# A change to a kernel

A Trainium2 kernel in raw Bass. Each change is traced through the code before it is run; then its result is given, and at the end why.

## The inputs

From the reference program:

~~~python
kernel_name = 'mk_gnn_resnorm_d2_gnn_r64_2a4d6d'
~~~

The reference program's inputs, by name, type and shape:

~~~text
x: float32 [512, 512]
src: int32 [16384]
dst: int32 [16384]
edge_attr_8: float32 [16384, 8]
edge_type_2: int32 [16384]
L0_gnn_Wq: float32 [512, 512]
L0_gnn_bq: float32 [512]
L0_gnn_Wk: float32 [512, 512]
L0_gnn_bk: float32 [512]
L0_gnn_Wv: float32 [512, 512]
L0_gnn_bv: float32 [512]
L0_gnn_Wo: float32 [512, 512]
L0_gnn_bo: float32 [512]
L0_gnn_ln1_g: float32 [512]
L0_gnn_ln1_b: float32 [512]
L0_gnn_ln2_g: float32 [512]
L0_gnn_ln2_b: float32 [512]
L0_gnn_W1: float32 [512, 1024]
L0_gnn_b1: float32 [1024]
L0_gnn_W2: float32 [1024, 512]
L0_gnn_b2: float32 [512]
L1_gnn_basis1: float32 [30, 512, 512]
L1_gnn_att1: float32 [2, 30]
L1_gnn_gate_w1: float32 [2, 512, 1]
L1_gnn_root1: float32 [512, 512]
L1_gnn_bias1: float32 [512]
L1_gnn_basis2: float32 [30, 512, 512]
L1_gnn_att2: float32 [2, 30]
L1_gnn_gate_w2: float32 [2, 512, 1]
L1_gnn_root2: float32 [512, 512]
L1_gnn_bias2: float32 [512]
~~~

## The kernel

This version passes the check below. Parts that the changes do not touch are left out, as marked.

~~~python
from contextlib import ExitStack
import concourse.bass as bass
from concourse import mybir
F32, BF16, F16 = mybir.dt.float32, mybir.dt.bfloat16, mybir.dt.float16
I32, U32 = mybir.dt.int32, mybir.dt.uint32
ALU = mybir.AluOpType
ACT = mybir.ActivationFunctionType
AX = mybir.AxisListType.X
RMAX = bass.bass_isa.ReduceOp.max
P = 128
N = 512
C = 512
# ... lines 13 to 20 stand in the diff
EC = EDGES // P
# ... lines 22 to 32 stand in the diff
RHS_W = UW * BIN
GROUPS = 4
BP = GROUPS * BASES
TILE_ROWS = 4
TILES = C // GROUPS // TILE_ROWS
RING = 4
NO_EDGE = 2.0 ** 100
# ... lines 40 to 46 stand in the diff
    return start, end - step + 1, step
def build(nc, x, src, dst, etype, attr, cols, rows, wq, wk, wv, wo, w1, w2, basis, att, gates, roots, out):
    edge_rows = nc.dram_tensor("edge_rows", (NS * P, FIELDS), F32).ap()
    w_rows = nc.dram_tensor("w_rows", (2, TYPES * GROUPS, P, C), F32).ap()
    ctx = ExitStack()
    with ctx:
        def sb(name, shape, dt=F32):
            return ctx.enter_context(nc.sbuf_tensor(name, shape, dt))
        def sem(name):
            return ctx.enter_context(nc.semaphore(name))
        dense = sb("dense", [P, NC * NM * N])
        mats = dense[:, :].rearrange("p (c a r) -> p c a r", c=NC, a=NM)
        qk = sb("qk", [P, 2 * H * N])
        q_t = qk[:, 0:H * N].rearrange("p (h n) -> p h n", h=H)
        k_t, heads_t = (qk[:, a * N:(a + NC) * N].rearrange("p (c n) -> p c n", c=NC) for a in (H, H + NC))
        v1 = sb("v1", [P, NC, H // 2, 3, D])
        x0 = sb("x0", [P, NC, C])
        ring = sb("ring", [P, RING, TILE_ROWS * C])
        wrows = sb("wrows", [P, 2, 2, C])
        pool_mem = sb("pool_mem", [P, 7200])
# ... lines 67 to 80 stand in the diff
        colv = sb("colv", [P, 4 * 6 + 8])
        bq_scaled = sb("bq_scaled", [P, NC])
        stats = sb("stats", [P, NC, 6])
        mv = sb("mv", [P, NC, 2])
        rstd = sb("rstd", [P, NC])
# ... lines 86 to 92 stand in the diff
            for s in shape:
                n *= s
            size = n * (2 if dt in (BF16, F16) else 4) // 4
            v = base[:, start:start + size]
            v = v if dt == F32 else v.bitcast(dt)
            if len(shape) == 2:
                v = v.rearrange("p (a b) -> p a b", a=shape[0])
# ... lines 100 to 111 stand in the diff
        attr_sb, at = carve(pool_mem, at, [EC, H])
# ... lines 113 to 143 stand in the diff
        none_t, none = probs, ring[:, 3, :].rearrange("p (c n) -> p c n", c=NC)
        row4 = wrows[:, :, :, :].rearrange("p a b n -> p (a b) n")
        wo_sb = ring[:, 0, :].rearrange("p (c n) -> p c n", c=NC)
        w1_sb = ring[:, 1:3, :].rearrange("p a n -> p (a n)").rearrange("p (c n) -> p c n", c=NC)
        w2_sb, root_a, w_a = mats[:, :, 0:2], mats[:, :, 2], mats[:, :, 3:5]
        w_b, root_b = mats[:, :, 5:7], mats[:, :, 7]
        z2, z2_t, x1 = q_t[:, 0:4], q_t[:, 4:8], k_t
        h1_t = exps[:, :, :, :].rearrange("p a c n -> p (a c) n")
        msgs, (junk, at) = exps, carve(pool_mem, H * N, [2, N])
# ... lines 153 to 177 stand in the diff
        score_mm, max_ready, exp_done = sem("score_mm"), sem("max_ready"), sem("exp_done")
        exp_mm, prob_done, value_mm, head_done = (sem(n) for n in (
            "exp_mm", "prob_done", "value_mm", "head_done"))
        late_in, wo_in, w1_in, w2_in = sem("late_in"), sem("wo_in"), sem("w1_in"), sem("w2_in")
        wa_in, wb_in = sem("wa_in"), sem("wb_in")
        x1_mm, gates_in = sem("x1_mm"), sem("gates_in")
        z2_ready, z2_mm, z2_ev = sem("z2_ready"), sem("z2_mm"), sem("z2_ev")
        h1_mm, h1_ev, x2_mm = sem("h1_mm"), sem("h1_ev"), sem("x2_mm")
        y_ready, y_mm, y_ev = sem("y_ready"), sem("y_mm"), sem("y_ev")
        gate_ready, gate_ev = sem("gate_ready"), sem("gate_ev")
# ... lines 188 to 198 stand in the diff
            for layer in range(2):
                rows_of = basis[layer].rearrange("b (g i) o -> (b g) (i o)", g=GROUPS)
                to = w_rows[layer].rearrange("g (m j) o -> g m j o", j=TILE_ROWS)
                def load_tiles(m):
                    for k in range(RING):
                        sp.wait_ge(basis_mm, m + (layer * TILES + k + 1))
                        sp.dma_start(ring[0:BP, k, :], rows_of[:, bass.ds((m + k) * (TILE_ROWS * C), TILE_ROWS * C)])\
                          .then_inc(basis_in[k], 16)
                def store_rows(m):
                    for half in range(2):
                        sp.wait_ge(basis_ev, m + (layer * TILES + 2 * half + 2 + EV0))
                        for j in range(TILE_ROWS):
                            sp.dma_start(to[:, bass.ds(m + 2 * half, 2), j, :],
                                         wrows[32 * j:32 * j + TYPES * GROUPS, half, :, :]).then_inc(w_out[half], 16)
# ... lines 213 to 226 left out
            for layer, (w_to, root_to, w_done) in enumerate(((w_a, root_a, wa_in), (w_b, root_b, wb_in))):
                sp.wait_ge(prob_done, (5, 8)[layer] * NC)
                for c in range(NC):
                    sp.dma_start(w_to[:, c], w_rows[layer].rearrange("(t c) p n -> p c t n", t=TYPES)[:, c]).then_inc(w_done, 16)
                sp.dma_start(root_to, roots[layer].rearrange("(c p) n -> p c n", p=P)).then_inc(w_done, 16)
            sp.wait_ge(head_done, H)
            sp.dma_start(gate_rows, gates.unsqueeze(0).to_broadcast([P, 2 * TYPES, C])).then_inc(gates_in, 16)
            for c in range(NC):
                sp.wait_ge(out_ready, c + 1)
                sp.dma_start(out[c * P:(c + 1) * P, :], g1_out[:, c, :]).then_inc(out_done, 16)
            sp.wait_ge(out_done, 16 * NC)
        @block.gpsimd
        def _(pool):
            pool.iota(iota_bin[:, :], [[1, NBIN]], base=0, channel_multiplier=0,
# ... lines 241 to 247 stand in the diff
                               pattern=[[-1, P]], channel_multiplier=1).then_inc(consts, 1)
# ... lines 249 to 271 stand in the diff
                pool.tensor_copy(stage_idx[:, half, :], edge_idx[:, bass.ds(j, 8)]).then_inc(staged, 1)
                pool.tensor_copy(stage_row[:, half, :, :], fields[:, bass.ds(j, 8), :]).then_inc(staged, 1)
                pool.wait_ge(staged, n)
                pool.sem_inc(stage_go, 1)
                for k in range(8):
                    pool.indirect_dma_start(
                        out=edge_rows, out_offset=bass.IndirectOffsetOnAxis(ap=stage_idx[:, half, k:k + 1], axis=0),
# ... lines 279 to 303 stand in the diff
            act.sem_inc(basis_ev, EV0)
            def roots_of_variance(n):
                for c in range(NC):
                    act.wait_ge(var_ready, NC * n + c + 1)
                    act.activation(rstd[:, c:c + 1], rstd[:, c:c + 1], ACT.Sqrt).then_inc(std_ready, 1)
            def basis_rows(half, n, turn):
                if turn is not None:
                    act.wait_ge(w_out[half], turn)
# ... lines 312 to 317 stand in the diff
            for c in range(NC):
                act.activation(z_t[:, c, :], ps[:, c, :], ACT.Identity, scale=colv[:, c:c + 1],
# ... lines 320 to 345 stand in the diff
            for k in range(STEPS):
                h, r = divmod(k, NC)
                act.wait_ge(max_ready, k + 1)
                if h >= 2:
                    act.wait_ge(exp_mm, NC * (h - 1))
                act.activation(exps[:, h % 2, r, :], ps[:, r, :], ACT.Exp, scale=-1.0,
                               bias=neg_max[:, h, r:r + 1]).then_inc(exp_done, 1)
            roots_of_variance(1)
            act.wait_ge(z2_mm, NC)
            for c in range(NC):
                act.activation(z2_t[:, c, :], ps[:, c, :], ACT.Identity, scale=colv[:, 16 + c:17 + c],
                               bias=colv[:, 20 + c:21 + c]).then_inc(z2_ev, 1)
# ... lines 358 to 361 left out
            for layer in range(2):
                to, done, ev = ((y_t, y_mm, y_ev), (g1_t, g1_mm, g1_ev))[layer]
# ... lines 364 to 366 left out
                act.wait_ge(gate_ready, layer + 1)
                act.activation(gate[:, :, :], gate_dot[:, :, :], ACT.Sigmoid).then_inc(gate_ev, 1)
                act.wait_ge(gate_ev, layer + 1)
                for g in range(TYPES * NC):
                    t, c = divmod(g, NC)
                    act.wait_ge(msg_mm, TYPES * NC * layer + g + 1)
                    act.activation(msgs[:, t, c, :], ps[:, 4 + c, :], ACT.Copy,
                                   scale=gate[:, c, t:t + 1]).then_inc(msg_ev, 1)
            roots_of_variance(3)
        @block.vector
        def _(dve):
            count = [0]
            def step(ins):
# ... lines 380 to 386 stand in the diff
            step(dve.tensor_tensor(onehot_bin, bin_f.unsqueeze(1).to_broadcast([P, NBIN, EC]),
                                   iota_bin[:, :].unsqueeze(2).to_broadcast([P, NBIN, EC]), ALU.is_equal))
            flat_oh = onehot_bin.rearrange("p b e -> p (b e)")
# ... lines 390 to 392 left out
            step(dve.memset(bin_base[:, 0:1], 0.0))
            step(dve.tensor_copy(bin_cum[:, 1:NBIN + 1], running[:, :, EC - 1:EC].rearrange("p b e -> p (b e)")))
            dve.tensor_tensor(bin_cnt[:, :], bin_cum[:, 1:NBIN + 1], bin_cum[:, 0:NBIN], ALU.subtract).then_inc(cnt_ready, 1)
# ... lines 396 to 422 stand in the diff
                    step(dve.reciprocal(rstd[:, c:c + 1], rstd[:, c:c + 1]))
                    dve.tensor_scalar(to[:, c, :], v[:, c, :], mv[:, c, 0:1], rstd[:, c:c + 1], ALU.subtract, ALU.mult)\
                       .then_inc(ready, 1)
                for c in range(NC):
                    arrive(c)
                    step(dve.bn_stats(stats[:, c, :], v[:, c, :]))
                    step(dve.bn_aggr(mv[:, c, :], stats[:, c, :]))
                    dve.tensor_scalar(rstd[:, c:c + 1], mv[:, c, 1:2], EPS, None, ALU.add).then_inc(var_ready, 1)
# ... lines 431 to 474 stand in the diff
            dve.sem_inc(slot_added, ADDED0)
# ... lines 476 to 490 stand in the diff
                dve.tensor_scalar(none_t[:, c, :], none_t[:, c, :], 0.0, NO_EDGE, ALU.is_equal, ALU.mult).then_inc(none_ready, 1)
            def largest(k):
                h, r = divmod(k, NC)
                dve.wait_ge(score_mm, k + 1)
                dve.tensor_tensor_reduce(out=ps[:, r, :], in0=ps[:, r, :], in1=none[:, r, :], scale=1.0, scalar=NO_EDGE,
                                         op0=ALU.add, op1=ALU.min, accum_out=neg_max[:, h, r:r + 1]).then_inc(max_ready, 1)
            def prob(k):
                h, c = divmod(k, NC)
                dve.wait_ge(exp_mm, k + 1)
                if h >= 1:
# ... lines 501 to 521 stand in the diff
                    step(dve.tensor_tensor(x0[:, k - STEPS, :], x0[:, k - STEPS, :], row4[:, 0, :], ALU.add))
            def bring_x1(c):
                dve.wait_ge(x1_mm, c + 1)
# ... lines 525 to 534 left out
            def gate_dots(layer, v, c):
                for t in range(TYPES):
                    ins = dve.tensor_tensor_reduce(out=junk[:, t, :], in0=v[:, c, :], in1=gate_rows[:, TYPES * layer + t, :],
                                                   scale=1.0, scalar=0.0, op0=ALU.mult, op1=ALU.add,
# ... lines 539 to 562 left out
        def _(pe):
            mm = nc.tensor.matmul
            def transpose_rows(v, r, bank, ready, done):
                pe.wait_ge(ready, r + 1)
                for c in range(NC):
                    last = nc.tensor.transpose(ps[:, bank + c, r * P:(r + 1) * P], v[:, r, c * P:(c + 1) * P], ident[:, :])
                last.then_inc(done, 1)
            def product(bank, pairs, done=None, start=True, stop=True):
                for i, (l, r) in enumerate(pairs):
                    last = mm(ps[:, bank, :], l, r, start=start and i == 0, stop=stop and i == len(pairs) - 1)
                if done is not None:
                    last.then_inc(done, 1)
            def then_transposes(make, v, bank, ready, done):
                for n in range(NC):
                    make(n)
                    if n >= 1:
                        transpose_rows(v, n - 1, bank, ready, done)
                transpose_rows(v, NC - 1, bank, ready, done)
            def basis_tile(layer, k, n, turn):
# ... lines 582 to 632 stand in the diff
                transpose_rows(none_t, r, 0, none_ready, none_mm)
            pe.wait_ge(basis_ev, 2 * TILES + EV0)
            def scores(k):
# ... lines 636 to 640 left out
                mm(ps[:, r, :], q_t[:, h, r * P:(r + 1) * P], k_t[:, h // 2, :], start=True, stop=True).then_inc(score_mm, 1)
            def transpose_exps(k):
# ... lines 643 to 646 left out
                for r in range(NC):
                    last = nc.tensor.transpose(ps[:, 4 + k % 2, r * P:(r + 1) * P], exps[:, h % 2, r, c * P:(c + 1) * P],
# ... lines 649 to 730 left out
~~~

## The check

Each version is built for the chip and then run in the instruction-level simulator with its race detector on. The run must end, and the outputs must be finite and agree with the reference within bounds. A version can fail by a data race, a semaphore race, a deadlock, NaN or inf, wrong values, a read of memory that it has not written, or a refusal by the build. The simulator fills memory that was never written with NaN and refuses most reads of bytes that still belong to an earlier tile.

## Change 1, to the kernel above

~~~diff
--- before.py
+++ after.py
@@ -13,8 +13,6 @@
 NC = C // P
 H = 8
 D = C // H
-SLOT_TURN = 16
-TILED = 128
 HID = 1024
 NH = HID // P
 EDGES = 16384
@@ -22,11 +20,16 @@
 TYPES = 2
 BASES = 30
 EPS = 1e-5
+QKV_BANKS = (0, 1, 2, 3, 6, 7)
 SCALE = 1.0 / 8.0
 BIN = 16
 NBIN = N // BIN
-NS = 160
-FIELDS = 12
+GROUP = 2 * P
+NS = 192
+PAIRS = NS // 2
+FIELDS = 15
+FIRST = 24
+SLOT_TURN, TILED = 16, 32
 NM = H + TYPES
 UW = 3 * H + TYPES
 HI_W, LO_W = NM * BIN, H * BIN
@@ -40,7 +43,7 @@
 TINY = 1e-37
 STEPS = H * NC
 EXP_LAG, VALUE_LAG = 5, 7
-ADDED0, MM0, TILE0, EV0 = 2, 4, RING, 2
+ADDED0, MM0, TILE0, EV0 = 4, 4, RING, 2
 COLS = ["L0_gnn_ln1_g", "L0_gnn_ln1_b", "L0_gnn_bq", "L0_gnn_bk", "L0_gnn_ln2_g", "L0_gnn_ln2_b", "L0_gnn_b1"]
 ROWS = ["L0_gnn_bv", "L0_gnn_bo", "L0_gnn_b2", "L1_gnn_bias1", "L1_gnn_bias2"]
 def span(start, end, step):
@@ -67,14 +70,13 @@
         stage_idx = sb("stage_idx", [P, 2, 8], U32)
         stage_row = sb("stage_row", [P, 2, 8, FIELDS])
         ident = sb("ident", [P, P])
-        ident_b = sb("ident_b", [P, P], BF16)
         tri = sb("tri", [P, P])
         ones = sb("ones", [P, P])
-        zero_blk = sb("att_blk", [P, 2, 32])
+        att_blk = sb("att_blk", [P, 2, 32])
         iota_node = sb("iota_node", [P, N], F16)
-        iota_bin = sb("iota_bin", [P, NBIN])
-        iota_src = sb("iota_src", [P, BIN])
-        iota_slot = sb("iota_slot", [1, NS])
+        iota_bin = sb("iota_bin", [P, NBIN], F16)
+        iota_src = sb("iota_src", [P, BIN], BF16)
+        iota_pair = sb("iota_pair", [1, PAIRS])
         group_diff = sb("group_diff", [P, TYPES, GROUPS], I32)
         group_mask = sb("group_mask", [P, TYPES, GROUPS])
         att_sb = sb("att_sb", [BP, 2, TYPES])
@@ -86,7 +88,7 @@
         neg_max = sb("neg_max", [P, H, NC])
         gate_dot = sb("gate_dot", [P, NC, TYPES])
         gate = sb("gate", [P, NC, TYPES])
-        slot_off = sb("slot_off", [1, NS], I32)
+        pair_off = sb("pair_off", [1, PAIRS], I32)
         ps = ctx.enter_context(nc.psum_tensor("ps", [P, 8, 512], F32))
         def carve(base, start, shape, dt=F32):
             n = 1
@@ -100,12 +102,24 @@
             elif len(shape) == 3:
                 v = v.rearrange("p (a b c) -> p a b c", a=shape[0], b=shape[1])
             return v, start + size
-        onehot_bin, at = carve(dense, 0, [NBIN, EC])
-        running, at = carve(dense, at, [NBIN, EC])
+        onehot_bin, at = carve(dense, 0, [NBIN, EC], F16)
+        running, at = carve(dense, at, [NBIN, EC], F16)
+        places, at = carve(dense, at, [NBIN, EC])
         wqkv, at = carve(dense, at, [3, NC, C])
         z, at = carve(dense, at, [NC, C])
         z_t, at = carve(dense, at, [NC, N])
-        bv_row = dense[:, at:at + C]
+        bv_row, at = carve(dense, at, [C])
+        weight_f, at = carve(dense, at, [EC, H])
+        bin_cum, at = carve(dense, at, [NBIN + 1])
+        bin_base, at = carve(dense, at, [NBIN + 1])
+        bin_cnt, at = carve(dense, at, [NBIN])
+        bin_pairs_i, at = carve(dense, at, [NBIN], I32)
+        bin_pairs_s, at = carve(dense, at, [NBIN], I32)
+        bin_pairs, at = carve(dense, at, [NBIN])
+        bin_off, at = carve(dense, at, [NBIN])
+        bias_max, at = carve(dense, at, [H])
+        bias_top, at = carve(dense, at, [H])
+        assert at <= NC * NM * N
         src_i, at = carve(pool_mem, 0, [EC], I32)
         dst_i, at = carve(pool_mem, at, [EC], I32)
         typ_i, at = carve(pool_mem, at, [EC], I32)
@@ -113,31 +127,20 @@
         fields, at = carve(pool_mem, at, [EC, FIELDS])
         src_lo, at = carve(pool_mem, at, [EC], I32)
         src_hi, at = carve(pool_mem, at, [EC], I32)
-        bin_f, at = carve(pool_mem, at, [EC])
+        bin_f, at = carve(pool_mem, at, [EC], F16)
         pos, at = carve(pool_mem, at, [EC])
         pos_i, at = carve(pool_mem, at, [EC], I32)
         pos_lo, at = carve(pool_mem, at, [EC], I32)
         pos_hi, at = carve(pool_mem, at, [EC], I32)
         edge_idx, at = carve(pool_mem, at, [EC], U32)
-        filler = pool_mem[:, at:at + NS * FIELDS].rearrange("p (s f) -> p s f", f=FIELDS)
-        assert at + NS * FIELDS <= 7200
-        sort_mem = wrows[:, :, :, :].rearrange("p a b n -> p (a b n)")
-        bin_cum, at = sort_mem[:, 0:NBIN + 1], NBIN + 1
-        bin_base, at = sort_mem[:, at:at + NBIN + 1], at + NBIN + 1
-        bin_cnt, at = carve(sort_mem, at, [NBIN])
-        bin_slots_i, at = carve(sort_mem, at, [NBIN], I32)
-        bin_slots_s, at = carve(sort_mem, at, [NBIN], I32)
-        bin_slots, at = carve(sort_mem, at, [NBIN])
-        bin_off, at = carve(sort_mem, at, [NBIN])
-        bias_max, at = carve(sort_mem, at, [H])
-        bias_top, at = carve(sort_mem, at, [H])
+        filler, at = carve(pool_mem, at, [NS // 2, FIELDS])
+        fields_b = fields.rearrange("p e f -> p (e f)").bitcast(BF16).rearrange("p (e f) -> p e f", e=EC)
+        assert at <= 7200
         edges, at = carve(pool_mem, 0, [NS + 2, FIELDS])
-        factors, at = carve(pool_mem, at, [NS, UW], BF16)
-        in_bin, at = carve(pool_mem, at, [NS, BIN], BF16)
-        targets, at_t = carve(pool_mem, at, [4, N], BF16)
-        rhs, at_r = carve(pool_mem, at_t, [4, RHS_W], BF16)
-        weight_f, _ = carve(pool_mem, at, [NS, H])
-        assert at_r <= 7200 and at + NS * H <= 7200
+        edges_b = edges.rearrange("p s f -> p (s f)").bitcast(BF16).rearrange("p (s f) -> p s f", s=NS + 2)
+        targets, at = carve(pool_mem, at, [4, N], BF16)
+        rhs, at = carve(pool_mem, at, [4, RHS_W], BF16)
+        assert at <= 7200
         exps, at = carve(pool_mem, 0, [2, NC, N])
         probs, at = carve(pool_mem, at, [NC, N])
         inv_sum, at = carve(pool_mem, at, [N])
@@ -153,25 +156,25 @@
         gate_rows, at = carve(pool_mem, at, [2 * TYPES, C])
         y, y_t, g1_out, g1_t = z2, z2_t, x1, heads_t
         assert at <= 7200
-        edges_in, attr_in, x_in, small_in = sem("edges_in"), sem("attr_in"), sem("x_in"), sem("small_in")
+        src_in, edges_in, attr_in, x_in, small_in = sem("src_in"), sem("edges_in"), sem("attr_in"), sem("x_in"), sem("small_in")
         wqkv_in = sem("wqkv_in")
         consts, bin_const = sem("consts"), sem("bin_const")
-        filled, fill_done = sem("filled"), sem("fill_done")
+        filled, fill_done, pool_done = sem("filled"), sem("fill_done"), sem("pool_done")
         dve_done = sem("dve_done")
         att_ready = sem("att_ready")
         basis_in = [sem(f"basis_in{i}") for i in range(RING)]
         basis_mm, basis_ev = sem("basis_mm"), sem("basis_ev")
         w_out = [sem(f"w_out{i}") for i in range(2)]
-        pmax_ready, top_ready = sem("pmax_ready"), sem("top_ready")
+        pmax_ready, top_ready, weight_ready = sem("pmax_ready"), sem("top_ready"), sem("weight_ready")
         bins_read, bq_ready = sem("bins_read"), sem("bq_ready")
-        cnt_ready, cnt_mm, idx_ready = sem("cnt_ready"), sem("cnt_mm"), sem("idx_ready")
+        cnt_ready, cnt_mm, idx_ready, fields_ready = sem("cnt_ready"), sem("cnt_mm"), sem("idx_ready"), sem("fields_ready")
+        src_lo_ready, dve_fields = sem("src_lo_ready"), sem("dve_fields")
         staged, stage_go = sem("staged"), sem("stage_go")
         scattered = [sem(f"scattered{i}") for i in range(2)]
         sorted_in = sem("sorted_in")
         var_ready, std_ready = sem("var_ready"), sem("std_ready")
         z_ready, z_mm, z_ev = sem("z_ready"), sem("z_mm"), sem("z_ev")
         qk_mm, qk_ev, v_mm, v_ev = sem("qk_mm"), sem("qk_ev"), sem("v_mm"), sem("v_ev")
-        w_exp, factor_ready = sem("w_exp"), sem("factor_ready")
         target_ready = sem("target_ready")
         rhs_ready, slot_mm, slot_added = sem("rhs_ready"), sem("slot_mm"), sem("slot_added")
         none_ready, none_mm, none_ev = sem("none_ready"), sem("none_mm"), sem("none_ev")
@@ -188,11 +191,24 @@
         msg_mm, msg_ev, agg_mm = sem("msg_mm"), sem("msg_ev"), sem("agg_mm")
         g1_ready, g1_mm, g1_ev = sem("g1_ready"), sem("g1_mm"), sem("g1_ev")
         out_ready, out_done = sem("out_ready"), sem("out_done")
-        n_consts = 11
+        n_consts, early_consts = 11, 6
+        def edge_fields(eng, e, done, base):
+            hi, types, mid, lo = (fields_b[:, e, 4 + a:4 + b] for a, b in (
+                (0, H), (H, H + TYPES), (H + TYPES, 2 * H + TYPES), (2 * H + TYPES, UW)))
+            eng.tensor_copy(fields[:, e, 0:1].rearrange("p e f -> p (e f)"), dst_i[:, e]).then_inc(done, 1)
+            eng.tensor_copy(fields[:, e, 1:2].rearrange("p e f -> p (e f)"), src_lo[:, e]).then_inc(done, 1)
+            first, second = (types[:, :, t:t + 1].rearrange("p e f -> p (e f)") for t in range(TYPES))
+            eng.tensor_scalar(first, typ_i[:, e], 0.0, None, ALU.is_equal).then_inc(done, 1)
+            eng.tensor_tensor(mid, weight_f[:, e], hi, ALU.subtract).then_inc(done, 1)
+            eng.wait_ge(done, base + 4)
+            eng.tensor_scalar(second, first, -1.0, 1.0, ALU.mult, ALU.add).then_inc(done, 1)
+            eng.tensor_tensor(weight_f[:, e], weight_f[:, e], hi, ALU.subtract).then_inc(done, 1)
+            eng.wait_ge(done, base + 6)
+            eng.tensor_tensor(lo, weight_f[:, e], mid, ALU.subtract).then_inc(fields_ready, 1)
         block = ctx.enter_context(nc.Block())
         @block.sync
         def _(sp):
-            sp.dma_start(src_i, src).then_inc(edges_in, 16)
+            sp.dma_start(src_i, src).then_inc(src_in, 16)
             sp.dma_start(attr_sb, attr).then_inc(attr_in, 16)
             sp.dma_start(dst_i, dst).then_inc(edges_in, 16)
             sp.dma_start(typ_i, etype).then_inc(edges_in, 16)
@@ -241,7 +257,9 @@
                       allow_small_or_imprecise_dtypes=True).then_inc(bin_const, 1)
             pool.memset(ones[:, :], 1.0).then_inc(consts, 1)
             pool.memset(ident[:, :], 0.0).then_inc(consts, 1)
-            pool.wait_ge(consts, 2)
+            pool.iota(group_diff[:, :, :], [[0, TYPES], [-1, GROUPS]], base=0, channel_multiplier=1).then_inc(consts, 1)
+            pool.memset(att_blk[:, :, :], 0.0).then_inc(consts, 1)
+            pool.wait_ge(consts, 4)
             pool.affine_select(out=tri[:, :], in_=ones[:, :], compare_op=ALU.is_gt, fill=0.0, base=0,
                                pattern=[[1, P]], channel_multiplier=-1).then_inc(consts, 1)
             pool.affine_select(out=ident[:, :], in_=ident[:, :], compare_op=ALU.not_equal, fill=1.0, base=0,
@@ -249,23 +267,27 @@
             pool.memset(filler, 0.0).then_inc(filled, 1)
             pool.wait_ge(filled, 1)
             pool.memset(filler[:, :, 1:2], -1.0).then_inc(filled, 1)
-            pool.memset(filler[:, :, 4:FIELDS], -80.0).then_inc(filled, 1)
-            pool.wait_ge(filled, 3)
-            pool.dma_start(edge_rows.rearrange("(p s) f -> p s f", s=NS), filler).then_inc(fill_done, 16)
+            pool.wait_ge(filled, 2)
+            for half in range(2):
+                pool.dma_start(edge_rows.rearrange("(k p s) f -> k p s f", k=2, p=P)[half], filler).then_inc(fill_done, 16)
+            pool.wait_ge(pmax_ready, 1)
+            pool.partition_all_reduce(bias_top, bias_max, P, RMAX).then_inc(pool_done, 1)
+            pool.wait_ge(pool_done, 1)
+            pool.tensor_scalar(bias_top, bias_top, -1.0, None, ALU.mult).then_inc(top_ready, 1)
+            pool.wait_ge(edges_in, 32)
+            pool.wait_ge(src_lo_ready, 1)
+            pool.wait_ge(weight_ready, H + 1)
+            edge_fields(pool, slice(0, FIRST), pool_done, 1)
             pool.iota(iota_node[:, :], [[1, N]], base=0, channel_multiplier=0,
                       allow_small_or_imprecise_dtypes=True).then_inc(consts, 1)
             pool.iota(iota_src[:, :], [[1, BIN]], base=0, channel_multiplier=0,
                       allow_small_or_imprecise_dtypes=True).then_inc(consts, 1)
-            pool.iota(iota_slot[:, :], [[1, NS]], base=0, channel_multiplier=0,
+            pool.iota(iota_pair[:, :], [[1, PAIRS]], base=0, channel_multiplier=0,
                       allow_small_or_imprecise_dtypes=True).then_inc(consts, 1)
-            pool.iota(group_diff[:, :, :], [[0, TYPES], [-1, GROUPS]], base=0, channel_multiplier=1).then_inc(consts, 1)
-            pool.memset(zero_blk[:, :, :], 0.0).then_inc(consts, 1)
             pool.memset(q_t, 0.0).then_inc(consts, 1)
             pool.memset(v1[:, :, :, 1, :], 1.0).then_inc(consts, 1)
-            pool.wait_ge(pmax_ready, 1)
-            pool.partition_all_reduce(bias_top[:, :], bias_max[:, :], P, RMAX).then_inc(top_ready, 1)
             pool.wait_ge(idx_ready, 1)
-            pool.wait_ge(fill_done, 16)
+            pool.wait_ge(fill_done, 32)
             def scatter(j, half, turn, n):
                 if turn is not None:
                     pool.wait_ge(scattered[half], turn)
@@ -279,25 +301,31 @@
                         in_=stage_row[:, half, k, :], in_offset=None).then_inc(scattered[half], 16)
             for half in range(2):
                 scatter(8 * half, half, None, 2 * half + 2)
-            with pool.Fori(*span(16, EC, 16)) as j:
+            scatter(16, 0, 8 * 16, 6)
+            pool.wait_ge(idx_ready, 2)
+            pool.wait_ge(fields_ready, 2)
+            scatter(24, 1, 8 * 16, 8)
+            with pool.Fori(*span(32, EC, 16)) as j:
                 for half in range(2):
                     scatter(j + 8 * half, half, j * 8, j // 4 + (2 * half + 2))
             for i in range(2):
                 pool.wait_ge(scattered[i], EC // 2 * 16)
             pool.dma_start(edges[:, 0:NS, :], edge_rows.rearrange("(p s) f -> p s f", s=NS)).then_inc(sorted_in, 16)
-            pool.wait_ge(factor_ready, 1)
+            pool.wait_ge(sorted_in, 16)
             with pool.Fori(*span(0, NS, 4)) as s:
                 for k in range(4):
                     pool.wait_ge(slot_mm, s + (k + 1))
-                    pool.tensor_tensor(
+                    pool.scalar_tensor_tensor(
                         rhs[:, k, :].rearrange("p (a r) -> p a r", r=BIN),
-                        factors[:, bass.ds(s + k, 1), :].rearrange("p s a -> p (s a)").unsqueeze(2).to_broadcast([P, UW, BIN]),
-                        in_bin[:, bass.ds(s + k, 1), :].to_broadcast([P, UW, BIN]), ALU.mult).then_inc(rhs_ready, 1)
+                        iota_src[:, :].unsqueeze(1).to_broadcast([P, UW, BIN]),
+                        edges[:, bass.ds(s + k, 1), 1:2].rearrange("p s f -> p (s f)"),
+                        edges_b[:, bass.ds(s + k, 1), 4:4 + UW].rearrange("p s a -> p (s a)").unsqueeze(2)
+                        .to_broadcast([P, UW, BIN]), ALU.is_equal, ALU.mult).then_inc(rhs_ready, 1)
         @block.scalar
         def _(act):
-            act.dma_start(x0[:, :, :], x.rearrange("(c p) n -> p c n", p=P)).then_inc(x_in, 16)
             act.dma_start(att_sb[:, :, :], att).then_inc(small_in, 16)
             act.dma_start(colv[:, :], cols).then_inc(small_in, 16)
+            act.dma_start(x0[:, :, :], x.rearrange("(c p) n -> p c n", p=P)).then_inc(x_in, 16)
             act.dma_start(bv_row, rows[0:1, :].to_broadcast([P, C])).then_inc(small_in, 16)
             for i, w in enumerate((wq, wk, wv)):
                 act.dma_start(wqkv[:, i], w.rearrange("(c p) n -> p c n", p=P)).then_inc(wqkv_in, 16)
@@ -312,6 +340,15 @@
                 for k in range(2):
                     act.wait_ge(basis_mm, n + (k + 1 + TILE0))
                     act.activation(wrows[:, half, k, :], ps[:, 4 + k, :], ACT.Copy).then_inc(basis_ev, 1)
+            act.wait_ge(attr_in, 16)
+            act.wait_ge(top_ready, 1)
+            for h in range(H):
+                act.activation(weight_f[:, :, h:h + 1], attr_sb[:, :, h:h + 1], ACT.Exp,
+                               bias=bias_top[:, h:h + 1]).then_inc(weight_ready, 1)
+            act.wait_ge(weight_ready, H)
+            act.activation(fields_b[:, :, 4:4 + H], weight_f, ACT.Copy).then_inc(weight_ready, 1)
+            for half in range(2):
+                basis_rows(half, 2 * half, None)
             roots_of_variance(0)
             act.wait_ge(small_in, 48)
             act.wait_ge(z_mm, NC)
@@ -320,26 +357,23 @@
                                bias=colv[:, 4 + c:5 + c]).then_inc(z_ev, 1)
             act.wait_ge(bq_ready, 1)
             act.wait_ge(consts, n_consts)
-            for g in range(2 * NC):
+            for g in range(3 * NC):
                 kind, m = divmod(g, NC)
-                act.wait_ge(qk_mm, g + 1)
+                bank = QKV_BANKS[g % len(QKV_BANKS)]
+                if kind < 2:
+                    act.wait_ge(qk_mm, g + 1)
                 if kind == 0:
                     for e in range(2):
                         own = slice(D * e, D * e + D)
-                        act.activation(q_t[own, 2 * m + e, :], ps[own, 4 + m, :], ACT.Identity, scale=-SCALE,
+                        act.activation(q_t[own, 2 * m + e, :], ps[own, bank, :], ACT.Identity, scale=-SCALE,
                                        bias=bq_scaled[own, m:m + 1]).then_inc(qk_ev, 1)
-                else:
-                    act.activation(k_t[:, m, :], ps[:, m, :], ACT.Identity, bias=colv[:, 12 + m:13 + m]).then_inc(qk_ev, 1)
-            for half in range(2):
-                basis_rows(half, 2 * half, None)
-            with act.Fori(*span(4, TILES, 4)) as m:
+                elif kind == 1:
+                    act.activation(k_t[:, m, :], ps[:, bank, :], ACT.Identity, bias=colv[:, 12 + m:13 + m]).then_inc(qk_ev, 1)
+                n = RING + 2 * g
+                basis_rows(g % 2, n, 64 * (n // RING))
+            with act.Fori(*span(TILES - RING, 2 * TILES, 4)) as m:
                 for half in range(2):
                     basis_rows(half, m + 2 * half, m * 16)
-            act.wait_ge(sorted_in, 16)
-            act.activation(weight_f, edges[:, 0:NS, 4:FIELDS], ACT.Exp).then_inc(w_exp, 1)
-            with act.Fori(*span(0, TILES, 4)) as m:
-                for half in range(2):
-                    basis_rows(half, m + (TILES + 2 * half), m * 16 + TILES * 16)
             for c in range(NC):
                 act.wait_ge(none_mm, NC)
                 act.activation(none[:, c, :], ps[:, c, :], ACT.Copy).then_inc(none_ev, 1)
@@ -380,7 +414,7 @@
                 count[0] += 1
                 ins.then_inc(dve_done, 1)
                 dve.wait_ge(dve_done, count[0])
-            dve.wait_ge(edges_in, 48)
+            dve.wait_ge(src_in, 16)
             dve.wait_ge(bin_const, 1)
             step(dve.tensor_scalar(src_hi, src_i, 4, None, ALU.logical_shift_right))
             step(dve.tensor_copy(bin_f, src_hi))
@@ -396,27 +430,25 @@
             dve.wait_ge(attr_in, 16)
             dve.tensor_reduce(bias_max[:, :], attr_sb.rearrange("p e h -> p h e"), AX, ALU.max).then_inc(pmax_ready, 1)
             dve.wait_ge(cnt_mm, 1)
-            step(dve.tensor_scalar(bin_slots_i[:, :], ps[:, 7, NBIN:2 * NBIN], float(P - 1), None, ALU.add))
-            step(dve.tensor_scalar(bin_slots_s[:, :], bin_slots_i[:, :], 7, None, ALU.logical_shift_right))
-            step(dve.tensor_copy(bin_slots[:, :], bin_slots_s[:, :]))
-            step(dve.tensor_tensor_scan(bin_base[:, 1:NBIN + 1], bin_slots[:, :], bin_slots[:, :], 0.0, ALU.add, ALU.max))
-            step(dve.scalar_tensor_tensor(bin_off[:, :], bin_base[:, 0:NBIN], float(P), ps[:, 7, 0:NBIN], ALU.mult, ALU.add))
+            step(dve.tensor_scalar(bin_pairs_i[:, :], ps[:, 7, NBIN:2 * NBIN], float(GROUP - 1), None, ALU.add))
+            step(dve.tensor_scalar(bin_pairs_s[:, :], bin_pairs_i[:, :], 8, None, ALU.logical_shift_right))
+            step(dve.tensor_copy(bin_pairs[:, :], bin_pairs_s[:, :]))
+            step(dve.tensor_tensor_scan(bin_base[:, 1:NBIN + 1], bin_pairs[:, :], bin_pairs[:, :], 0.0, ALU.add, ALU.max))
+            step(dve.scalar_tensor_tensor(bin_off[:, :], bin_base[:, 0:NBIN], float(GROUP), ps[:, 7, 0:NBIN], ALU.mult, ALU.add))
             dve.sem_inc(bins_read, 1)
             step(dve.scalar_tensor_tensor(bin_off[:, :], bin_off[:, :], -1.0, bin_cum[:, 0:NBIN], ALU.add, ALU.subtract))
-            step(dve.tensor_tensor(running, running, bin_off[:, :].unsqueeze(2).to_broadcast([P, NBIN, EC]), ALU.add))
-            step(dve.tensor_tensor(running, running, onehot_bin, ALU.mult))
-            step(dve.tensor_reduce(pos, running.rearrange("p b e -> p e b"), AX, ALU.add))
-            step(dve.tensor_copy(pos_i, pos))
-            step(dve.tensor_scalar(pos_lo, pos_i, P - 1, None, ALU.bitwise_and))
-            step(dve.tensor_scalar(pos_hi, pos_i, 7, None, ALU.logical_shift_right))
-            step(dve.scalar_tensor_tensor(edge_idx, pos_lo, float(NS), pos_hi, ALU.mult, ALU.add))
-            step(dve.tensor_scalar(src_lo, src_i, BIN - 1, None, ALU.bitwise_and))
-            for f, v in ((0, dst_i), (1, src_lo), (2, typ_i)):
-                step(dve.tensor_copy(fields[:, :, f:f + 1].rearrange("p e f -> p (e f)"), v))
-            step(dve.memset(fields[:, :, 3:4], 0.0))
-            dve.wait_ge(top_ready, 1)
-            dve.tensor_tensor(fields[:, :, 4:FIELDS], attr_sb, bias_top[:, :].unsqueeze(1).to_broadcast([P, EC, H]),
-                              ALU.subtract).then_inc(idx_ready, 1)
+            def edge_places(e, n):
+                here = places[:, :, 0:n]
+                step(dve.tensor_tensor(here, running[:, :, e], bin_off.unsqueeze(2).to_broadcast([P, NBIN, n]), ALU.add))
+                step(dve.tensor_tensor(here, here, onehot_bin[:, :, e], ALU.mult))
+                step(dve.tensor_reduce(pos[:, e], here.rearrange("p b e -> p e b"), AX, ALU.add))
+                step(dve.tensor_copy(pos_i[:, e], pos[:, e]))
+                step(dve.tensor_scalar(pos_lo[:, e], pos_i[:, e], P - 1, None, ALU.bitwise_and))
+                step(dve.tensor_scalar(pos_hi[:, e], pos_i[:, e], 7, None, ALU.logical_shift_right))
+                dve.scalar_tensor_tensor(edge_idx[:, e], pos_lo[:, e], float(NS), pos_hi[:, e],
+                                         ALU.mult, ALU.add).then_inc(idx_ready, 1)
+            dve.tensor_scalar(src_lo, src_i, BIN - 1, None, ALU.bitwise_and).then_inc(src_lo_ready, 1)
+            edge_places(slice(0, FIRST), FIRST)
             def norm(n, v, to, ready, arrive):
                 def finish(c):
                     dve.wait_ge(std_ready, NC * n + c + 1)
@@ -431,44 +463,38 @@
                     if c >= 1:
                         finish(c - 1)
                 finish(NC - 1)
-            dve.wait_ge(x_in, 16)
-            norm(0, x0, z, z_ready, lambda c: None)
-            dve.wait_ge(consts, n_consts)
+            dve.wait_ge(consts, early_consts)
             step(dve.tensor_scalar(group_diff[:, :, :], group_diff[:, :, :], GROUPS - 1, None, ALU.bitwise_and))
             step(dve.tensor_scalar(group_mask[:, :, :], group_diff[:, :, :], 0.0, None, ALU.is_equal))
             dve.wait_ge(small_in, 48)
             for layer in range(2):
                 dve.tensor_tensor(
-                    zero_blk[0:BP, layer, 0:TYPES * GROUPS].rearrange("p (t g) -> p t g", t=TYPES), group_mask[0:BP, :, :],
+                    att_blk[0:BP, layer, 0:TYPES * GROUPS].rearrange("p (t g) -> p t g", t=TYPES), group_mask[0:BP, :, :],
                     att_sb[:, layer, :].unsqueeze(2).to_broadcast([BP, TYPES, GROUPS]), ALU.mult).then_inc(att_ready, 1)
-            step(dve.tensor_copy(ident_b[:, :], ident[:, :]))
             dve.tensor_scalar(bq_scaled[:, :], colv[:, 8:12], -SCALE, None, ALU.mult).then_inc(bq_ready, 1)
-            cmp = dense[0:1, 0:NS * NBIN].rearrange("p (s b) -> p s b", b=NBIN)
-            step(dve.tensor_tensor(cmp, bin_base[0:1, 0:NBIN].unsqueeze(1).to_broadcast([1, NS, NBIN]),
-                                   iota_slot[:, :].unsqueeze(2).to_broadcast([1, NS, NBIN]), ALU.is_le))
-            slot_f = dense[0:1, NS * NBIN:NS * NBIN + NS]
-            step(dve.tensor_reduce(slot_f, cmp, AX, ALU.add))
-            step(dve.tensor_scalar(slot_off[:, :], slot_f, -1.0, float(BIN), ALU.add, ALU.mult))
+            dve.wait_ge(x_in, 16)
+            norm(0, x0, z, z_ready, lambda c: None)
+            edge_places(slice(FIRST, EC), EC - FIRST)
+            dve.wait_ge(edges_in, 32)
+            dve.wait_ge(src_lo_ready, 1)
+            dve.wait_ge(weight_ready, H + 1)
+            edge_fields(dve, slice(FIRST, EC), dve_fields, 0)
+            dve.wait_ge(consts, n_consts)
+            cmp = dense[0:1, 0:PAIRS * NBIN].rearrange("p (s b) -> p s b", b=NBIN)
+            dve.wait_ge(idx_ready, 2)
+            step(dve.tensor_tensor(cmp, bin_base[0:1, 0:NBIN].unsqueeze(1).to_broadcast([1, PAIRS, NBIN]),
+                                   iota_pair[:, :].unsqueeze(2).to_broadcast([1, PAIRS, NBIN]), ALU.is_le))
+            pair_f = dense[0:1, PAIRS * NBIN:PAIRS * NBIN + PAIRS]
+            step(dve.tensor_reduce(pair_f, cmp, AX, ALU.add))
+            step(dve.tensor_scalar(pair_off[:, :], pair_f, -1.0, float(BIN), ALU.add, ALU.mult))
             for c in range(NC):
                 dve.wait_ge(v_mm, c + 1)
-                dve.tensor_tensor(v1[:, c, :, 0:3:2, :], ps[:, 4 + c, :].rearrange("p (m e d) -> p m e d", e=2, d=D),
+                dve.tensor_tensor(v1[:, c, :, 0:3:2, :], ps[:, QKV_BANKS[(2 * NC + c) % len(QKV_BANKS)], :].rearrange("p (m e d) -> p m e d", e=2, d=D),
                                   bv_row.rearrange("p (m e d) -> p m e d", e=2, d=D), ALU.add).then_inc(v_ev, 1)
             dve.wait_ge(v_ev, NC)
             step(dve.memset(dense[:, :], 0.0))
             dve.wait_ge(sorted_in, 16)
             step(dve.memset(edges[:, NS:NS + 2, :], 0.0))
-            hi, mid, lo = (factors[:, :, a:a + H] for a in (0, H + TYPES, 2 * H + TYPES))
-            step(dve.tensor_tensor(in_bin, edges[:, 0:NS, 1:2].to_broadcast([P, NS, BIN]),
-                                   iota_src[:, :].unsqueeze(1).to_broadcast([P, NS, BIN]), ALU.is_equal))
-            step(dve.tensor_scalar(factors[:, :, H:H + 1], edges[:, 0:NS, 2:3], 0.0, None, ALU.is_equal))
-            step(dve.tensor_scalar(factors[:, :, H + 1:H + 2], edges[:, 0:NS, 2:3], 0.0, None, ALU.not_equal))
-            dve.wait_ge(w_exp, 1)
-            step(dve.tensor_copy(hi, weight_f))
-            step(dve.tensor_tensor(weight_f, weight_f, hi, ALU.subtract))
-            step(dve.tensor_copy(mid, weight_f))
-            step(dve.tensor_tensor(weight_f, weight_f, mid, ALU.subtract))
-            dve.tensor_copy(lo, weight_f).then_inc(factor_ready, 1)
-            dve.wait_ge(factor_ready, 1)
             def target(s, k):
                 dve.tensor_scalar(targets[:, k, :], iota_node[:, :], edges[:, bass.ds(s, 1), 0:1].rearrange("p s f -> p (s f)"),
                                   None, ALU.is_equal).then_inc(target_ready, 1)
@@ -476,15 +502,17 @@
             target(0, 0)
             target(1, 1)
             with dve.Fori(*span(0, NS, 8)) as s:
-                for k in range(8):
+                for k in range(0, 8, 2):
                     target(s + (k + 2), (k + 2) % 4)
-                    offset = dve.value_load(slot_off[0:1, bass.ds(s + k, 1)], min_val=0, max_val=N - BIN)
-                    dve.wait_ge(slot_mm, s + (k + 1 + MM0))
+                    target(s + (k + 3), (k + 3) % 4)
+                    offset = dve.value_load(pair_off[0:1, bass.ds(s // 2 + k // 2, 1)], min_val=0, max_val=N - BIN)
+                    dve.wait_ge(slot_mm, s + (k + 2 + MM0))
                     dve.wait_ge(slot_added, s + (k + ADDED0))
                     to = mats.rearrange("p c a r -> p (c a) r")[:, :, bass.ds(offset, BIN)]\
                         .rearrange("p (b a) r -> p b a r", b=2)
-                    got = ps[:, 2 * (k % 2):2 * (k % 2) + 2, 0:2 * HI_W].rearrange("p b (a r) -> p b a r", r=BIN)
-                    dve.tensor_tensor(to, got, to, ALU.add).then_inc(slot_added, 1)
+                    bank = k % 4
+                    got = ps[:, bank:bank + 2, 0:2 * HI_W].rearrange("p b (a r) -> p b a r", r=BIN)
+                    dve.tensor_tensor(to, got, to, ALU.add).then_inc(slot_added, 2)
             dve.wait_ge(slot_added, NS + ADDED0)
             for c in range(NC):
                 step(dve.tensor_tensor(none_t[:, c, :], mats[:, c, H, :], mats[:, c, H + 1, :], ALU.add))
@@ -501,21 +529,23 @@
                     dve.wait_ge(value_mm, k + 1 - NC)
                 dve.tensor_tensor(probs[:, c, :], ps[:, 4 + k % 2, :], mats[:, c, h, :], ALU.mult).then_inc(prob_done, 1)
             def head_out(h):
-                o, e = ps[:, 6 + h % 2, :], h % 2
-                mine, others = slice(D * e, D * e + D), slice(D * (1 - e), D * (1 - e) + D)
-                dve.wait_ge(value_mm, NC * (h + 1))
-                step(dve.tensor_scalar(inv_sum[mine], o[others], TINY, None, ALU.max))
-                step(dve.reciprocal(inv_sum[mine], inv_sum[mine]))
-                dve.tensor_tensor(heads_t[mine, h // 2, :], o[mine], inv_sum[mine], ALU.mult).then_inc(head_done, 1)
-                dve.wait_ge(head_done, h + 1)
+                halves = [(slice(D * e, D * e + D), slice(D * (1 - e), D * (1 - e) + D)) for e in range(2)]
+                for e, (mine, others) in enumerate(halves):
+                    dve.wait_ge(value_mm, NC * (h + e + 1))
+                    step(dve.tensor_scalar(inv_sum[mine], ps[others, 6 + e, :], TINY, None, ALU.max))
+                step(dve.reciprocal(inv_sum, inv_sum))
+                for e, (mine, others) in enumerate(halves):
+                    dve.tensor_tensor(heads_t[mine, h // 2, :], ps[mine, 6 + e, :], inv_sum[mine],
+                                      ALU.mult).then_inc(head_done, 1)
+                dve.wait_ge(head_done, h + 2)
             dve.wait_ge(none_ev, NC)
             for k in range(STEPS + VALUE_LAG + 1):
                 if k < STEPS:
                     largest(k)
                 if 0 <= k - EXP_LAG < STEPS:
                     prob(k - EXP_LAG)
-                if k - VALUE_LAG > 0 and (k - VALUE_LAG) % NC == 0:
-                    head_out((k - VALUE_LAG) // NC - 1)
+                if k - VALUE_LAG > 0 and (k - VALUE_LAG) % (2 * NC) == 0:
+                    head_out((k - VALUE_LAG) // NC - 2)
                 if k == STEPS:
                     dve.wait_ge(late_in, 16)
                 if STEPS <= k < STEPS + NC:
@@ -582,51 +612,65 @@
                 pe.wait_ge(basis_in[k], turn)
                 pe.wait_ge(basis_ev, n + 1)
                 for j in range(TILE_ROWS):
-                    last = mm(ps[32 * j:32 * j + 32, 4 + k % 2, :], zero_blk[0:BP, layer, :],
+                    last = mm(ps[32 * j:32 * j + 32, 4 + k % 2, :], att_blk[0:BP, layer, :],
                               ring[0:BP, k, j * C:(j + 1) * C], start=True, stop=True)
                 last.then_inc(basis_mm, 1)
             pe.sem_inc(basis_mm, TILE0)
             pe.sem_inc(slot_mm, MM0)
-            pe.wait_ge(consts, n_consts)
+            pe.wait_ge(consts, early_consts)
             pe.wait_ge(cnt_ready, 1)
             mm(ps[:, 7, 0:NBIN], tri[:, :], bin_cnt[:, :], start=True, stop=True)
             mm(ps[:, 7, NBIN:2 * NBIN], ones[:, :], bin_cnt[:, :], start=True, stop=True).then_inc(cnt_mm, 1)
+            pe.wait_ge(att_ready, 2)
+            for n in range(RING):
+                basis_tile(0, n, n, 16)
             for r in range(NC):
                 transpose_rows(z, r, 0, z_ready, z_mm)
             pe.wait_ge(wqkv_in, 48)
             pe.wait_ge(z_ev, NC)
             pe.wait_ge(bins_read, 1)
-            for g in range(2 * NC):
+            for g in range(3 * NC):
                 kind, m = divmod(g, NC)
-                product((4, 0)[kind] + m, [(wqkv[:, kind, c, m * P:(m + 1) * P], z_t[:, c, :]) for c in range(NC)], qk_mm)
-            for n in range(NC):
-                pe.wait_ge(qk_ev, 2 * (n + 1))
-                product(4 + n, [(z_t[:, c, n * P:(n + 1) * P], wqkv[:, 2, c, :]) for c in range(NC)], v_mm)
-            pe.wait_ge(v_ev, 2)
-            pe.wait_ge(att_ready, 2)
-            with pe.Fori(*span(0, TILES, RING)) as m:
+                bank = QKV_BANKS[g % len(QKV_BANKS)]
+                if g >= len(QKV_BANKS):
+                    f = g - len(QKV_BANKS)
+                    pe.wait_ge(qk_ev, 2 * (f + 1) if f < NC else NC + f + 1)
+                own = slice(m * P, (m + 1) * P)
+                if kind < 2:
+                    product(bank, [(wqkv[:, kind, c, own], z_t[:, c, :]) for c in range(NC)], qk_mm)
+                else:
+                    product(bank, [(z_t[:, c, own], wqkv[:, 2, c, :]) for c in range(NC)], v_mm)
+                for n in range(RING + 2 * g, RING + 2 * g + 2):
+                    basis_tile(0, n % RING, n, 16 * (n // RING + 1))
+            for n in range(TILES - RING, TILES):
+                basis_tile(0, n % RING, n, 16 * (n // RING + 1))
+            with pe.Fori(*span(TILES, 2 * TILES - TILED // RING, RING)) as m:
                 for k in range(RING):
-                    basis_tile(0, k, m + k, m * (16 // RING) + 16)
+                    basis_tile(1, k, m + k, m * (16 // RING) + 16)
+            pe.wait_ge(qk_ev, 3 * NC)
+            pe.wait_ge(v_ev, NC)
             def slot(s, k):
                 pe.wait_ge(target_ready, s + (k + 1))
                 pe.wait_ge(rhs_ready, s + (k + 1))
-                pe.wait_ge(slot_added, s + (k + 1))
+                if k % 2 == 0:
+                    pe.wait_ge(slot_added, s + (k + 2))
                 for c in range(NC):
-                    o = ps[:, 2 * (k % 2) + c // 2, HI_W * (c % 2):HI_W * (c % 2) + HI_W]
+                    bank = k // 2 % 2 * 2 + c // 2
+                    o = ps[:, bank, HI_W * (c % 2):HI_W * (c % 2) + HI_W]
                     t = targets[:, k % 4, c * P:(c + 1) * P]
-                    mm(o, t, rhs[:, k % 4, 0:HI_W], start=True, stop=False)
+                    mm(o, t, rhs[:, k % 4, 0:HI_W], start=k % 2 == 0, stop=False)
                     mm(o[:, 0:LO_W], t, rhs[:, k % 4, HI_W:HI_W + LO_W], start=False, stop=False)
-                    last = mm(o[:, 0:LO_W], t, rhs[:, k % 4, HI_W + LO_W:RHS_W], start=False, stop=True)
+                    last = mm(o[:, 0:LO_W], t, rhs[:, k % 4, HI_W + LO_W:RHS_W], start=False, stop=k % 2 == 1)
                 last.then_inc(slot_mm, 1)
             with pe.Fori(*span(0, TILED, SLOT_TURN)) as s:
                 for k in range(SLOT_TURN):
                     slot(s, k)
                     if k % 4 == 3:
                         t = k // 4
-                        m = s // (SLOT_TURN // RING) + t
-                        basis_tile(1, t, m + TILES, s + (TILES * 16 // RING + 16))
-            with pe.Fori(*span(TILED, NS, 4)) as s:
-                for k in range(4):
+                        first = 2 * TILES - TILED // RING
+                        basis_tile(1, t, s // (SLOT_TURN // RING) + (first + t), s + (first * 16 // RING + 16))
+            with pe.Fori(*span(TILED, NS, 8)) as s:
+                for k in range(8):
                     slot(s, k)
             pe.wait_ge(slot_added, NS + ADDED0)
             for r in range(NC):
~~~

### Trace

1. Hunks in order.
 - Constants: NS=192, PAIRS=96, FIELDS=15, FIRST=24, TILED=32, ADDED0=4, QKV_BANKS.
 - Allocations: ident_b goes, att_blk and pair_off are renamed, iotas become 16-bit.
 - Carves: sort scratch and weight_f move into dense; fields carry bf16 factors at 4:30.
 - Semaphores: src_in, pool_done, weight_ready, fields_ready, src_lo_ready, dve_fields are new; edge_fields is added.
 - Pool: six early constants, filler in two DMAs, exp bias, edge_fields on 0:24, scatter split at 24, rhs by scalar_tensor_tensor.
 - Act: Exp of the attributes, basis tiles interleaved with q and k evacuation.
 - DVE: edge_places in two parts, norm moved, pair offsets, slots added in pairs, heads finished in pairs.
 - PE: basis tiles between products, slot pairs accumulated in PSUM.

2. Do the carves fit? In dense: onehot 2048, running to 4096, places to 8192, wqkv to 14336, z to 16384, z_t to 18432, bv_row to 18944, weight_f to 19968, small tables to 20210. The limit is 4*10*512=20480, so `assert at <= NC * NM * N` holds. In pool_mem, edges take 194*15=2910, targets 1024, rhs 4*416/2=832: 4766 of 7200. Row bytes: 15 fp32 words are 30 bf16 values and 4+26=30, so every field is written or zero filled.

3. Do the constant counts match? Early: ones, ident, group_diff, att_blk, tri, ident select, which is 6. Later: iota_node, iota_src, iota_pair, q_t, v1, giving 11. These meet `n_consts, early_consts = 11, 6`.

4. Can startup deadlock? DVE gives pmax_ready, Pool gives top_ready, Act gives weight_ready H+1=9, Pool then runs edge_fields. Act's first basis rows need PE tiles, which need `pe.wait_ge(att_ready, 2)`; DVE gives that before norm. src_lo_ready comes before edge_places. No cycle appears.

5. edge_fields semaphore arithmetic: on Pool base=1 after the all-reduce, four increments reach 5=base+4, two more reach 7=base+6. On DVE base=0 gives 4 and 6. The last operation, `eng.tensor_tensor(lo, ...)`, increments fields_ready. Does Pool wait for its own lo before `pool.tensor_copy(stage_row...)` reads fields 0:8? It waits only for idx_ready 1 and fill_done 32; `pool.wait_ge(fields_ready, 2)` comes before scatter(24). Five Pool operations lie between, and each Q7 core reads only partitions it wrote itself. The GPSIMD page warns about a different core's partitions, and here each core finishes its share of one instruction before the next. This is unguarded by a semaphore and remains a possible race report.

6. Basis counts. The prologue makes tiles 0..3, twelve products make 4..27, `range(TILES - RING, TILES)` makes 28..31, the loop makes 32..55, and 32 slots with one tile per four make 56..63. Act: 4, then 24, then `span(TILES - RING, 2 * TILES, 4)` from 28 to 64. For g=0, n=4 the w_out turn is 64, which is four row DMAs of 16; for m=28, 448=7*64. They agree.

7. QKV banks: g=0..5 use 0,1,2,3,6,7; g=6,7 use 0,1; g=8..11 use 2,3,6,7. Reuse at g=6 waits qk_ev 2 (q group 0, two halves); g=10 has f=4 and waits 9, the first k; g=11 waits 10. Basis uses banks 4 and 5 only. DVE reads V at (8+c)%6, the same banks. PE waits `bins_read` before bank 7 is reused. These close.

8. Memory reuse: cmp and pair_f occupy dense 0:3168 on partition 0 after idx_ready 2, so running and onehot are spent. The dense memset follows v_ev 4. Pool's weight_f reads precede its later constants, whose completion on every core gives consts 11, which DVE has awaited. DVE's own last read of weight_f is a same-engine write-after-read with many stepped operations between.

9. Slot pair handshake. slot_added starts at 4. PE k=0 waits 2, k=2 waits 4, k=4 waits 6, reached after the first pair adds 2. DVE at k=0 waits slot_mm 0+2+4=6, both slots done over MM0=4. At s=8,k=4 it waits 18, slots 0..13 complete. At s=184,k=6 it waits 196=192+4. Final slot_added is 4+192=196=NS+ADDED0. Banks: DVE k%4 gives 0,2,0,2 and PE `k // 2 % 2 * 2` gives the same. Targets k+2 and k+3 overwrite slots of the preceding pair, already awaited. The handshake holds.

10. What does the pair accumulate? HI_W=10*16=160, so c=0 takes columns 0:160 and c=1 columns 160:320 of one bank, on all 128 partitions. By hand for pair (0,1), bank 0:
 - k=0,c=0: `start=k % 2 == 0` is True; columns 0:160 are written and their bits set, then two lo parts accumulate.
 - k=0,c=1: start is True again in bank 0. The Trainium skill's PSUM page says first_mm clears the bits of the whole 2 KiB bank over the written quadrants. Bits for 0:160 become clear; data stays. Columns 160:320 get their bits.
 - k=1,c=0: start is False and the bits at 0:160 are clear, so the hi matmul overwrites slot 0's sum with slot 1's alone. The lo matmuls then add to slot 1 only.
 - k=1,c=1: the bits at 160:320 are still set, so it accumulates correctly.
 Bank 1 repeats this with c=2 losing and c=3 keeping. The old code finished each c group before the next start, so its clears did no harm.

11. Is the loss real in data? `dve.tensor_tensor(to, got, to, ALU.add)` adds the bank once per pair. Every even slot's contribution to destination chunks 0 and 2 vanishes, in all 96 pairs. An even slot is the first 128 places of a 256-edge group, so real edges stand there. The mats sums and edge counts for half the nodes lose many edges; none_t, probs and heads follow. Missing edges give smaller or zero counts, NO_EDGE stays finite and TINY guards the reciprocal, so no NaN arises.

12. Head pairs: head_out(0) at k=15 waits value_mm 4 and 8; banks 6 and 7 are read separately and both inv_sum halves are written before the reciprocal. PE's matching head_done wait is in omitted lines and is not judged.

13. Weighing: the cleared bits corrupt sums on every schedule, with all handshakes in order. The unawaited lo field on Pool is a possible race report. The forecast is a run that ends with finite outputs far from the reference, because the second start in each bank drops the first slot of the pair for c=0 and c=2.

Verdict before the run: it gives wrong values (chance of passing: 7 in 100).

### Result

The version was refused by the build.

~~~text
ValueError: I-580: Engine Pool is invalid for TensorScalarPtr instruction. Must be DVE. A scalar_tensor_tensor runs only on the Vector engine (DVE), and the compiler refuses the program. Use nc.vector.scalar_tensor_tensor
  line 771, in kernel: build(nc, t["x"], t["src"], t["dst"], t["etype"], t["attr"], t["cols"], t["rows"], t["wq"], t["wk"], t["wv"],
  line 254, in build: @block.gpsimd
  line 318, in _: pool.scalar_tensor_tensor(
~~~

## Trying a fix

The message refuses `pool.scalar_tensor_tensor(`, kernel line 318: that instruction is DVE only. The change replaced Pool's `tensor_tensor` product with it so as to drop `factors` and `in_bin`. Pool needs a product of two tensors again. The packed factors in `edges_b` can stay; only the comparison needs DVE. Its bf16 result takes 192*16/2=1536 words, and 4766+1536=6302 of 7200, so DVE can build it once after `sorted_in` and signal Pool.
Two places behind the refusal are mended too. Step 10's interleaved starts clear a sibling group's written-bits; finishing both slots of one `c` before the next prevents that. Step 5's `lo` write has no completion wait before Pool reads `fields`; waiting on `done` before `fields_ready` supplies it, whichever engine finishes first.

~~~diff
--- before.py
+++ after.py
@@ -141,4 +141,5 @@
         targets, at = carve(pool_mem, at, [4, N], BF16)
         rhs, at = carve(pool_mem, at, [4, RHS_W], BF16)
+        in_bin, at = carve(pool_mem, at, [NS, BIN], BF16)
         assert at <= 7200
         exps, at = carve(pool_mem, 0, [2, NC, N])
@@ -176,5 +177,5 @@
         z_ready, z_mm, z_ev = sem("z_ready"), sem("z_mm"), sem("z_ev")
         qk_mm, qk_ev, v_mm, v_ev = sem("qk_mm"), sem("qk_ev"), sem("v_mm"), sem("v_ev")
-        target_ready = sem("target_ready")
+        target_ready, in_bin_ready = sem("target_ready"), sem("in_bin_ready")
         rhs_ready, slot_mm, slot_added = sem("rhs_ready"), sem("slot_mm"), sem("slot_added")
         none_ready, none_mm, none_ev = sem("none_ready"), sem("none_mm"), sem("none_ev")
@@ -205,5 +206,7 @@
             eng.tensor_tensor(weight_f[:, e], weight_f[:, e], hi, ALU.subtract).then_inc(done, 1)
             eng.wait_ge(done, base + 6)
-            eng.tensor_tensor(lo, weight_f[:, e], mid, ALU.subtract).then_inc(fields_ready, 1)
+            eng.tensor_tensor(lo, weight_f[:, e], mid, ALU.subtract).then_inc(done, 1)
+            eng.wait_ge(done, base + 7)
+            eng.sem_inc(fields_ready, 1)
         block = ctx.enter_context(nc.Block())
         @block.sync
@@ -313,13 +316,13 @@
             pool.dma_start(edges[:, 0:NS, :], edge_rows.rearrange("(p s) f -> p s f", s=NS)).then_inc(sorted_in, 16)
             pool.wait_ge(sorted_in, 16)
+            pool.wait_ge(in_bin_ready, 1)
             with pool.Fori(*span(0, NS, 4)) as s:
                 for k in range(4):
                     pool.wait_ge(slot_mm, s + (k + 1))
-                    pool.scalar_tensor_tensor(
+                    pool.tensor_tensor(
                         rhs[:, k, :].rearrange("p (a r) -> p a r", r=BIN),
-                        iota_src[:, :].unsqueeze(1).to_broadcast([P, UW, BIN]),
-                        edges[:, bass.ds(s + k, 1), 1:2].rearrange("p s f -> p (s f)"),
                         edges_b[:, bass.ds(s + k, 1), 4:4 + UW].rearrange("p s a -> p (s a)").unsqueeze(2)
-                        .to_broadcast([P, UW, BIN]), ALU.is_equal, ALU.mult).then_inc(rhs_ready, 1)
+                        .to_broadcast([P, UW, BIN]),
+                        in_bin[:, bass.ds(s + k, 1), :].to_broadcast([P, UW, BIN]), ALU.mult).then_inc(rhs_ready, 1)
         @block.scalar
         def _(act):
@@ -496,4 +499,7 @@
             dve.wait_ge(sorted_in, 16)
             step(dve.memset(edges[:, NS:NS + 2, :], 0.0))
+            dve.tensor_tensor(in_bin, edges[:, 0:NS, 1:2].to_broadcast([P, NS, BIN]),
+                              iota_src[:, :].unsqueeze(1).to_broadcast([P, NS, BIN]), ALU.is_equal).then_inc(in_bin_ready, 1)
+            dve.wait_ge(in_bin_ready, 1)
             def target(s, k):
                 dve.tensor_scalar(targets[:, k, :], iota_node[:, :], edges[:, bass.ds(s, 1), 0:1].rearrange("p s f -> p (s f)"),
@@ -655,12 +661,15 @@
                 if k % 2 == 0:
                     pe.wait_ge(slot_added, s + (k + 2))
+                    return
                 for c in range(NC):
                     bank = k // 2 % 2 * 2 + c // 2
                     o = ps[:, bank, HI_W * (c % 2):HI_W * (c % 2) + HI_W]
-                    t = targets[:, k % 4, c * P:(c + 1) * P]
-                    mm(o, t, rhs[:, k % 4, 0:HI_W], start=k % 2 == 0, stop=False)
-                    mm(o[:, 0:LO_W], t, rhs[:, k % 4, HI_W:HI_W + LO_W], start=False, stop=False)
-                    last = mm(o[:, 0:LO_W], t, rhs[:, k % 4, HI_W + LO_W:RHS_W], start=False, stop=k % 2 == 1)
-                last.then_inc(slot_mm, 1)
+                    for i in (k - 1, k):
+                        t = targets[:, i % 4, c * P:(c + 1) * P]
+                        mm(o, t, rhs[:, i % 4, 0:HI_W], start=i < k, stop=False)
+                        mm(o[:, 0:LO_W], t, rhs[:, i % 4, HI_W:HI_W + LO_W], start=False, stop=False)
+                        last = mm(o[:, 0:LO_W], t, rhs[:, i % 4, HI_W + LO_W:RHS_W], start=False, stop=i == k)
+                        if c == NC - 1:
+                            last.then_inc(slot_mm, 1)
             with pe.Fori(*span(0, TILED, SLOT_TURN)) as s:
                 for k in range(SLOT_TURN):
~~~

Pool again issues a plain product, and `in_bin` fits and is signalled before its first read. Each PSUM group now finishes before the next start in its bank; `slot_mm` still rises once per slot, after that slot's last read. The refusal came inside the Pool block, so the DVE and PE code has not yet been built: the pair offset expression, the left-out head waits or a reused scratch range may still fail. Those risks leave the chance moderately good. Chance of passing: 66 in 100.

The patched version passed the check.

The run confirms that the build accepts Pool's `tensor_tensor` product with the DVE-made `in_bin`, and that the whole passes; the patched version was not run on a chip. The patch cures the refusal. The sentence before the patch that the comparison needs DVE is too strong: `edge_fields` issues a `tensor_scalar` with `ALU.is_equal` on Pool, and the build accepts it there. The fused instruction is bound to DVE; building `in_bin` on DVE is a choice. The patch gives up the fused comparison, and PE can no longer start an even slot before the odd slot's inputs are ready. The reordered matmuls and the `done` wait were not tested alone, so neither is proven needed.

## Why change 1 failed

The deciding rule is the build's own: `scalar_tensor_tensor` is an instruction of the Vector engine only, and the compiler refuses the program wherever another engine issues it, whatever its semaphores or values. Before the change the comparison ran on DVE, ahead of the loop, and Pool issued only a `tensor_tensor` on two ready tensors, an instruction that the build accepts there.

On a chip. The build refuses this version, so no program exists and nothing reaches a chip.

The trace in hindsight. Step 1 listed "rhs by scalar_tensor_tensor" as a Pool change, and no later step tested whether Pool may issue it; steps 9 and 10 took `rhs` as produced. The diff shows engine and opcode together, and the deleted line was a `pool.tensor_tensor`: that swap called for an engine check. Step 1 also says that the iotas become 16-bit, but only `iota_bin` and `iota_src` change: `iota_node` was F16 already, and `iota_pair` is declared without a dtype and so is F32. Step 5 miscounts too: six Pool operations, not five, lie between the `lo` write and the first read of `fields`, since the `stage_idx` copy follows the five constants. Neither slip has a part in the refusal.

Steps 10 and 11 describe a second fault, in PSUM, that the refusal kept from being run. The patched version does not have it: both slots of one `c` finish before the next `start` in that bank.

Step 5's unawaited `lo` is gone there too: Pool waits for `pool_done` at 1 + 7 = 8 before it goes on. Whether the checker would have reported either was not run. Step 13 ranked wrong values first, although a build refusal precedes any run.

To carry over. When an edit brings in `scalar_tensor_tensor`, whatever its two operations, check that the issuing engine is DVE before tracing any semaphores or values; on any other engine the build refuses it.
